# A change to a kernel

A Trainium2 kernel in raw Bass. Each change is traced through the code before it is run; then its result is given, and at the end why.

## The inputs

From the reference program:

~~~python
kernel_name = 'mk_conv_preact_d2_conv_nchw64_r2_24f79a'
~~~

The reference program's inputs, by name, type and shape:

~~~text
x: float32 [32, 32, 56, 56]
L0_conv_w: float32 [32, 32, 3, 3]
L0_conv_gamma: float32 [32]
L0_conv_beta: float32 [32]
L0_conv_bn_mean: float32 [32]
L0_conv_bn_var: float32 [32]
L1_conv_wp_a: float32 [18, 32, 3, 3]
L1_conv_bp_a: float32 [18]
L1_conv_wc_a: float32 [32, 32, 3, 3]
L1_conv_w1_a: float32 [32, 32, 1, 1]
L1_conv_b1_a: float32 [32]
L1_conv_wp_p: float32 [18, 32, 3, 3]
L1_conv_bp_p: float32 [18]
L1_conv_wc_p: float32 [32, 32, 3, 3]
L1_conv_w1_p: float32 [32, 32, 1, 1]
L1_conv_b1_p: float32 [32]
L1_conv_w0: float32 [32, 32, 5, 5]
L1_conv_b0: float32 [32]
~~~

## The kernel

This version passes the check below. Parts that the changes do not touch are left out, as marked.

~~~python
import numpy as np
import concourse.bass as bass
from concourse import mybir
from contextlib import ExitStack
F32 = mybir.dt.float32
BF16 = mybir.dt.bfloat16
U32 = mybir.dt.uint32
ALU = mybir.AluOpType
ACT = mybir.ActivationFunctionType
AX = mybir.AxisListType
B, C, H, W = 32, 32, 56, 56
KW = W // 2 + 1
IMG = H * W
TAPS = 9
NB = 2
QB = 4
NQ = B // QB
# ... lines 18 to 24 stand in the diff
NK = NB * T
SLOTS = 6
NU = NK // SLOTS
# ... lines 28 to 33 stand in the diff
CELL = 4 * C
CG = 4
NG = C // CG
# ... lines 37 to 42 stand in the diff
MAGIC = float(2 ** 23)
PI = float(np.pi)
TWO_PI_HI = 6.28125
TWO_PI_LO = float(2 * np.pi - 6.28125)
# ... lines 47 to 60 stand in the diff
    x1_d = nc.dram_tensor("x1_d", (B * C, IMG), F32, kind="Internal").ap()
    xg_d = nc.dram_tensor("xg_d", (B, C, H, W), F32, kind="Internal").ap()
    table_d = nc.dram_tensor("table_d", (2 * NB * QB * CELLS, CELL), F32, kind="Internal").ap()
    off_d = nc.dram_tensor("off_d", (NB, 128 * T, OFF), F32, kind="Internal").ap()
    point_d = nc.dram_tensor("point_d", (NB, B * H, ROW), F32, kind="Internal").ap()
    def_d = nc.dram_tensor("def_d", (NB, 128 * T * C), F32, kind="Internal").ap()
    table_v = table_d.rearrange("(s x y) k -> s x y k", s=2 * NB * QB, x=TX)
    ctx = ExitStack()
    with ctx:
        def sb(name, shape, dt=F32):
            return ctx.enter_context(nc.sbuf_tensor(name, shape, dt))
        def sem(name):
            return ctx.enter_context(nc.semaphore(name))
# ... lines 74 to 77 left out
        ident = sb("ident", [128, 128])
        base = sb("base", [128, T, OFF])
# ... lines 80 to 90 stand in the diff
        bn_bias = sb("bn_bias", [128, 1])
        small = sb("small", [128, 16])
        stats = sb("stats", [128, 7, 6])
        ones = sb("ones", [128, 128])
        gath = sb("gath", [128, SLOTS, TAPS * CELL])
        idx_slot = sb("idx_slot", [128, SLOTS, TAPS], U32)
        idx_all = sb("idx_all", [128, NK, TAPS], U32)
        wgt = sb("wgt", [128, NK, TAPS, 4])
# ... lines 99 to 105 stand in the diff
            def take(parts, n):
                at[0] += n
# ... lines 108 to 114 stand in the diff
        l_q = take(128, (H + 2) * (W + 2) // 2).bitcast(BF16).rearrange("p (h w) -> p h w", h=H + 2)
# ... lines 116 to 138 stand in the diff
        ps_xt = [ctx.enter_context(nc.psum_tensor(f"ps_xt{i}", [128, 512], F32)) for i in range(HALF)]
        ps_def = ctx.enter_context(nc.psum_tensor("ps_def", [128, 512], F32))
        consts_in = sem("consts_in")
        setup_out = sem("setup_out")
        zeros_ready = sem("zeros_ready")
        turn = [sem("pool_turn"), sem("dve_turn")]
        zeroed = sem("zeroed")
        setup_dve = sem("setup_dve")
        setup_act = sem("setup_act")
        setup_sum = sem("setup_sum")
        stage_open = sem("stage_open")
        front_full = [sem(f"front_full{i}") for i in range(2)]
        front_free = [sem(f"front_free{i}") for i in range(2)]
        back_full = [sem(f"back_full{i}") for i in range(2)]
        back_free = [sem(f"back_free{i}") for i in range(2)]
        x_in = sem("x_in")
# ... lines 155 to 161 left out
        xg_in = sem("xg_in")
# ... lines 163 to 165 left out
        root_ready = sem("root_ready")
        ratio_ready = sem("ratio_ready")
# ... lines 168 to 174 stand in the diff
        x1_in = sem("x1_in")
        angle_ready = sem("angle_ready")
        trig_ready = sem("trig_ready")
        mix_ready = sem("mix_ready")
# ... lines 179 to 190 stand in the diff
        weighted = sem("weighted")
        xo_ready = sem("xo_ready")
# ... lines 193 to 196 left out
        def_out = sem("def_out")
        def wait(eng, s, n):
            if not (isinstance(n, int) and n <= 0):
                eng.wait_ge(s, n)
        def chained(eng, s, per, inst):
            n = [0]
            def link(ins=None):
                if ins is None:
                    assert n[0] == per, (s, n[0], per)
                    return
                n[0] += 1
# ... lines 208 to 222 stand in the diff
            return m * (BACK_FILLS // 2)
        def full(eng, ring, base0, n):
            wait(eng, (front_full if ring is front else back_full)[n % 2], base0 + n // 2 + 1)
            return ring[n % 2]
        def free(eng, ring, base0, n):
# ... lines 228 to 250 stand in the diff
                while m not in pieces and m not in (NU // 2 - 1, NU // 2, NU - 2, NU - 1):
                    m += 1
                mid(q, n, m + 1 - n)
                for name, f, step in pieces.get(m, []):
# ... lines 255 to 272 stand in the diff
            pool.wait_ge(zeroed, NB * QB * 16)
            with pool.Fori(0, NQ) as q:
                with pool.Fori(0, NU) as g:
                    for s in range(SLOTS):
                        pool.wait_ge(idx_ready, q * NK + g * SLOTS + s + 1)
                        pool.sem_inc(turn[0], 1)
# ... lines 279 to 283 left out
        def _(sp):
# ... lines 285 to 287 left out
            for tile, name in loads:
                sl = tuple(slice(None) for _ in tile.shape)
                sp.dma_start(tile[sl], a[name]).then_inc(consts_in, 16)
            sp.dma_start(l_x[:, 0:TAPS * 128], a["w_l0"]).then_inc(consts_in, 16)
            sp.wait_ge(zeros_ready, 1)
            half = NB * QB
            z = l_t[0:half, 0:TY * 2 * C].rearrange("p (y k) -> p y k", y=TY)
            sp.dma_start(table_v[0:half, 0, :, 0:2 * C], z).then_inc(setup_out, 16)
            sp.dma_start(table_v[0:half, H, :, 2 * C:4 * C], z).then_inc(setup_out, 16)
            zt = zeros[0:TX, :].rearrange("p (y k) -> p y k", y=TY)
# ... lines 298 to 375 stand in the diff
                             deform[:, br * T:(br + 1) * T, :].rearrange("p t c -> p (t c)")).then_inc(def_out, 16)
            def mid(q, g, n):
                if isinstance(g, int) and g == NU - 1:
# ... lines 379 to 392 stand in the diff
            pe.wait_ge(setup_dve, 1)
            nc.tensor.matmul(ps_def[:, 0:1], ones[:, :], small[:, 0:1], start=True, stop=True)\
                .then_inc(setup_sum, 1)
# ... lines 396 to 423 left out
            def stage(name, f, step, no):
# ... lines 425 to 439 left out
                elif name[:3] == "fft":
# ... lines 441 to 443 left out
                    if step == 0:
# ... lines 445 to 454 left out
                        for i in range(4):
                            bank = free(pe, front, b0, FK + i)
                            for j in range(4):
                                for r in range(2):
                                    ins = nc.tensor.matmul(
                                        bank[0:PH, j * 4 * KW:(j + 1) * 4 * KW],
# ... lines 461 to 468 stand in the diff
                            for j in range(min(4, KW - 4 * i)):
                                w0 = 4 * i + j
                                ins = nc.tensor.transpose(bank[:, j * PH:(j + 1) * PH],
                                                          s_map[br][:, w0 * C:(w0 + 4) * C], ident[0:PH, 0:PH])
                            ins.then_inc(front_full[(FZ[br] + i) % 2], 1)
# ... lines 474 to 486 stand in the diff
                    b0 = back_base(m)
                    if step == 1:
                        pe.wait_ge(mix_ready, m + 1)
                        for i in range(NG // 2):
                            bank = free(pe, back, b0, BY + i)
# ... lines 492 to 509 left out
                        for i in range(16):
                            bank = free(pe, back, b0, BZ + i)
                            for w0 in range(W_CUTS[i], W_CUTS[i + 1]):
                                j = w0 - W_CUTS[i]
                                ins = nc.tensor.transpose(bank[:, j * PH:(j + 1) * PH],
                                                          k_a[:, w0:w0 + 4, :].rearrange("p w c -> p (w c)"),
                                                          ident[0:PH, 0:PH])
# ... lines 517 to 531 stand in the diff
        def _(act):
            cp = lambda out, in_: nc.scalar.activation(out, in_, ACT.Copy)
            act.wait_ge(consts_in, 16 * 16)
            nc.scalar.activation(sign_w[:, :, :].rearrange("p t o -> p (t o)"), l_x[:, 0:TAPS * 128], ACT.Sign)
            nc.scalar.activation(l_t[:, 1920:1920 + TAPS * 128], l_x[:, 0:TAPS * 128], ACT.Abs).then_inc(setup_act, 1)
# ... lines 537 to 561 left out
            def stage(name, f, step, no):
                if step == 0 and name[:5] != "index":
                    wait(act, stage_open, no)
                if name == "l0":
                    if step == 0:
# ... lines 567 to 569 left out
                        for r in range(RFILLS):
# ... lines 571 to 574 left out
                            act.wait_ge(bn_ready, f * RFILLS + r + 1)
                            act.sem_inc(front_free[r % 2], 1)
# ... lines 577 to 579 left out
                elif name[:3] == "fft":
                    pr = int(name[3])
# ... lines 582 to 588 stand in the diff
                               bank[0:2 * W, 0:8 * H].rearrange("p (m r k) -> p m r k", m=4, r=2))\
                                .then_inc(g_ready, 1)
                            act.wait_ge(g_ready, m * 8 + i + 1)
                            act.sem_inc(front_free[(FX + i) % 2], 1)
                        for i in range(4):
                            bank = full(act, front, b0, FK + i)
                            v = bank[0:PH, 0:16 * KW].rearrange("p (m r k c) -> p r m k c", m=4, r=2, k=KW)
                            for r, dst in ((0, s_re), (1, s_im)):
                                ins = cp(dst.rearrange("p (k c) -> p k c", k=KW)[:, :, i * 8:(i + 1) * 8]
                                         .rearrange("p k (m c) -> p m k c", m=4), v[:, r])
                            ins.then_inc(front_free[(FK + i) % 2], 1)
                        act.wait_ge(front_free[(FK + 3) % 2], b0 + (FK + 3) // 2 + 1)
                        nc.scalar.activation(s_ax, s_re, ACT.Abs)
# ... lines 602 to 617 stand in the diff
                            cp(s_z[:, 4 * i:4 * i + n, :, 2:2 + H],
# ... lines 619 to 624 stand in the diff
                    b0 = back_base(m)
                    if step == 0:
# ... lines 627 to 633 left out
                    if step == 1:
# ... lines 635 to 640 left out
                        for i in range(NG // 2):
# ... lines 642 to 646 left out
                            act.wait_ge(a5_ready, m * (NG // 2) + i + 1)
                            act.sem_inc(back_free[(BA + i) % 2], 1)
                        for i in range(16):
                            bank = full(act, back, b0, BZ + i)
                            w0, w1 = W_CUTS[i], W_CUTS[i + 1]
                            cp(k_z[:, :, 2:2 + H, w0:w1].rearrange("p b h w -> p w b h"),
                               bank[:, 0:(w1 - w0) * PH].rearrange("p (w b h) -> p w b h", w=w1 - w0, b=PB))\
# ... lines 654 to 659 stand in the diff
            v = nc.vector
            dve.wait_ge(setup_act, 1)
            v.memset(zeros, 0.0)
            v.memset(l_t[:, 0:1500 + 420], 0.0).then_inc(zeros_ready, 1)
            v.memset(ones[:, :], 1.0)
            v.tensor_reduce(small[:, 0:1], l_t[:, 1920:1920 + TAPS * 128], AX.X, ALU.add)
            v.tensor_scalar(small[:, 2:3], bnp[:, 3:4], 1e-5, None, ALU.add).then_inc(setup_dve, 1)
# ... lines 667 to 712 left out
            def start():
                for s in range(SLOTS):
                    fill_slot(s, s)
            mid.start = start
            def rstd(link, n_th, f):
                dve.sem_inc(turn[1], 1)
                link(v.bn_aggr(small[:, 10:12], stats[:, :, :].rearrange("p a b -> p (a b)")))
                link(v.tensor_scalar(small[:, 5:6], small[:, 11:12], EPS_GN, None, ALU.add))
                dve.sem_inc(var_ready, 1)
                dve.wait_ge(std_ready, f * 2 + n_th + 1)
                link(v.reciprocal(small[:, 8:9], small[:, 6:7]))
                link(v.tensor_scalar(small[:, 7:8], small[:, 8:9], small[:, 8:9], small[:, 5:6], ALU.mult, ALU.mult))
# ... lines 725 to 731 stand in the diff
                        link = stage.link = chained(dve, chain_l0, DVE_L0, f)
                        v.memset(l_q[:, 0:1, :], 0.0)
# ... lines 734 to 736 left out
                        dve.wait_ge(x_in, f * 16 + 16)
# ... lines 738 to 762 left out
                    dve.sem_inc(xg_ready, 1)
                elif name[:3] == "fft":
                    pr = int(name[3])
# ... lines 766 to 777 stand in the diff
                        v.tensor_tensor(s_tm, s_ax, s_ay, ALU.min)
                        link(v.reciprocal(s_mx, s_mx))
                        v.tensor_tensor(s_at, s_tm, s_mx, ALU.mult).then_inc(ratio_ready, 1)
# ... lines 781 to 788 left out
                        dve.wait_ge(atan_ready, m + 1)
# ... lines 790 to 793 left out
                        link(v.tensor_scalar(s_mx, s_im, 0.0, 0.5, ALU.is_ge, ALU.subtract))
                        link(v.tensor_scalar(s_mx, s_mx, 2.0, None, ALU.mult))
# ... lines 796 to 811 stand in the diff
                    link = chained(dve, chain_idx[br], DVE_IDX - br, f)
                    if br == 0:
                        link(v.tensor_tensor(cell0[:, :], cell_sum[:, :], cell0[:, :], ALU.subtract))
                    dve.wait_ge(off_in, i * 16 + 16)
                    X, Y = slice(0, TAPS), slice(TAPS, OFF)
# ... lines 817 to 835 left out
                    dve.sem_inc(index_done, 1)
                else:
                    pr = int(name[4])
                    m = f * 2 + pr
                    b0 = back_base(m)
                    if step == 0:
# ... lines 842 to 849 stand in the diff
                        link(v.scalar_tensor_tensor(k_ph, k_k, -TWO_PI_HI, k_ph, ALU.mult, ALU.add))
                        link(v.scalar_tensor_tensor(k_ph, k_k, -TWO_PI_LO, k_ph, ALU.mult, ALU.add))
                        v.tensor_scalar(k_ph, k_ph, -PI_BELOW, PI_BELOW, ALU.max, ALU.min).then_inc(angle_ready, 1)
# ... lines 853 to 858 left out
                        for r, t in enumerate((k_cs, k_sn)):
                            p0, p1 = (t[:, i * ROW:(i + 1) * ROW].rearrange("p (w g c) -> p w g c", w=KW, g=NG)
# ... lines 861 to 875 stand in the diff
        k = np.outer(np.arange(n), np.arange(m)) % H
# ... lines 877 to 901 left out
    px = np.arange(128 * T)
# ... lines 903 to 915 left out
def layouts(inputs):
# ... lines 917 to 920 left out
    for b in range(QB):
# ... lines 922 to 929 stand in the diff
        for n in range(TAPS):
            a3, b3 = divmod(n, 3)
            for ch in (n, TAPS + n):
                for dh in range(3):
                    for dw in range(3):
# ... lines 935 to 945 stand in the diff
    for g in range(4):
# ... lines 947 to 953 stand in the diff
    from concourse.bass_utils import run_bass_kernel_spmd
# ... lines 955 to 962 left out
~~~

## The check

Each version is built for the chip and then run in the instruction-level simulator with its race detector on. The run must end, and the outputs must be finite and agree with the reference within bounds. A version can fail by a data race, a semaphore race, a deadlock, NaN or inf, wrong values, a read of memory that it has not written, or a refusal by the build. The simulator fills memory that was never written with NaN and refuses most reads of bytes that still belong to an earlier tile. The race detector takes semaphore waits and drains, with what follows from them, as order. Queue order serves between TensorE's matmuls and transposes, except in the row-tile case below; on another engine it does not order a compute instruction's write after an earlier compute instruction's read, whatever the distance. It also counts as data races, when nothing orders them, two engines on one PSUM bank and 32-partition quadrant, reads included; two matmuls from different row tiles of one tiling mode into one bank and quadrant; and two Pool instructions in which different Q7 cores both read or both write the same 16 partitions, the cores being counted from each operand's start partition. A wait on an engine's compute instruction covers its earlier compute instructions. Most reads of SBUF or PSUM bytes last written under another tensor's name are refused, padding included.

## Change 1, to the kernel above

~~~diff
--- before.py
+++ after.py
@@ -18,7 +18,6 @@
 PB = 2
 PH = PB * H
 ZP = 60
-PO = ZP + H
 SPX = H * KW
 QPX = QB * SPX
 T = -(-QPX // 128)
@@ -28,6 +27,7 @@
 HALF = SLOTS // 2
 OFF = 2 * TAPS
 PT = OFF + C
+PTP = 64
 ROW = KW * C
 TX, TY = H + 1, KW + 1
 CELLS = TX * TY
@@ -37,6 +37,7 @@
 RB = 7
 RFILLS = H // RB
 RPX = RB * W
+CFILLS = RFILLS // 2
 EPS_GN = 1e-5
 EPS_SPEC = 1e-8
 LEVELS = 15.0
@@ -47,14 +48,15 @@
 PI_BELOW = 3.1415925
 L0_FILLS = RFILLS
 KWG = -(-KW // 4)
-OFILLS = 3
-FFT_FILLS = 8 + 4 + NB * (KWG + OFILLS)
+O_COLS = [0, 8, 16, 24, KW]
+OFILLS = len(O_COLS) - 1
+FFT_FILLS = 8 + 4 + NB * (KWG + 2 * OFILLS)
 FRONT_FILLS = L0_FILLS + 2 * FFT_FILLS
 WCOLS = W + 1
 W_CUTS = [round(i * WCOLS / 16) for i in range(17)]
-BACK_FILLS = NG // 2 + NG // 2 + 16 + RFILLS
-DVE_L0, DVE_FFT, DVE_IDX, DVE_BACK = 21, 13, 13, 9
-ACT_FFT, ACT_BACK = 1, 2
+BACK_FILLS = NG // 2 + NG // 2 + 16 + CFILLS
+DVE_L0, DVE_FFT, DVE_IDX, DVE_BACK = 21, 13, 13, 10
+ACT_BACK = 2
 def build(nc, a):
     x_rows = a["x"].rearrange("b c h w -> (b c) (h w)")
     out_rows = a["out"].rearrange("b c h w -> (b c) (h w)")
@@ -80,11 +82,11 @@
         mask = sb("mask", [128, T, TAPS])
         cell0 = sb("cell0", [128, T])
         cell_sum = sb("cell_sum", [128, T])
-        w_off = sb("w_off", [128, NB, 4, PT])
-        b_off = sb("b_off", [PO, NB, PT])
+        w_off = sb("w_off", [128, NB, 4, PTP])
+        b_off = sb("b_off", [2 * PTP, NB])
         w_def = sb("w_def", [3 * C, NB, 3, C])
         w5 = sb("w5", [128, 5, 2, C])
-        b5 = sb("b5", [PB * C, 1])
+        b5 = sb("b5", [2 * PB * C, 1])
         bnp = sb("bnp", [128, 4])
         sign_w = sb("sign_w", [128, TAPS, 128], BF16)
         bn_scale = sb("bn_scale", [128, 1])
@@ -99,7 +101,7 @@
         xo = sb("xo", [128, HALF, TAPS * C])
         xo_t = sb("xo_t", [3 * C, HALF, 3 * 128])
         deform = sb("deform", [128, NK, C])
-        US = 27400
+        US = 22100
         u = sb("u", [128, US])
         def areas():
             at = [0]
@@ -108,7 +110,7 @@
                 assert at[0] <= US, at[0]
                 return u[0:parts, at[0] - n:at[0]]
             return take
-        zeros = u[:, US - TY * CELL:US]
+        zeros = gath[:, :, :].rearrange("p s n -> p (s n)")[:, 0:TY * CELL]
         take = areas()
         l_x, l_t, l_s = take(128, IMG), take(128, IMG), take(128, 2 * RPX)
         l_s = l_s.rearrange("p (i n) -> p i n", i=2)
@@ -116,23 +118,27 @@
         take = areas()
         s_x = take(H, PB * C * W).rearrange("p (b n) -> p b n", b=PB)
         s_g = take(2 * W, 16 * 2 * PH).rearrange("p (g r b k) -> p g r b k", g=16, r=2, b=PB)
-        s_re, s_im, s_ax, s_ay, s_ss, s_sq, s_rt, s_tm, s_mx, s_at, s_sw, s_xn = (
-            take(PH, ROW) for _ in range(12))
+        s_re, s_im = take(PH, ROW), take(PH, ROW)
+        s_ax, s_ay, s_ss, s_sq, s_rt, s_tm, s_mx = (u[0:PH, i * ROW:(i + 1) * ROW] for i in range(7))
+        assert 7 * ROW <= PB * C * W + 16 * 2 * PH
+        s_at, s_sw, s_xn = (take(PH, ROW) for _ in range(3))
         s_map = [take(PH, 32 * C) for _ in range(NB)]
         s_z = take(128, KW * PB * ZP).rearrange("p (w b h) -> p w b h", w=KW, b=PB)
-        s_off = [take(PO, KW * OFF).rearrange("p (w o) -> p w o", w=KW) for _ in range(NB)]
-        s_pt = [take(PO, ROW).rearrange("p (w o) -> p w o", w=KW) for _ in range(NB)]
-        take = areas()
-        n_off = take(128, T * OFF).rearrange("p (t o) -> p t o", t=T)
-        n_pos, n_fl, n_gt = (take(128, T * OFF).rearrange("p (t o) -> p t o", t=T) for _ in range(3))
-        n_w1, n_w0 = (take(128, T * OFF).rearrange("p (t o) -> p t o", t=T) for _ in range(2))
-        n_id = take(128, T * TAPS).rearrange("p (t o) -> p t o", t=T)
+        s_zr = s_z.rearrange("p w b h -> p (w b) h")
+        s_t = take(2 * PTP, OFILLS * 4 * PH).rearrange("p (i n) -> p i n", i=OFILLS)
+        s_off = [take(PH, KW * OFF).rearrange("p (w o) -> p w o", w=KW) for _ in range(NB)]
+        s_pt = [take(PH, ROW).rearrange("p (w o) -> p w o", w=KW) for _ in range(NB)]
+        n_area = sb("n_area", [128, 6, T, OFF])
+        n_off, n_pos, n_fl, n_gt, n_w1, n_w0 = (n_area[:, i] for i in range(6))
+        n_id = sb("n_id", [128, T, TAPS])[:, :, :]
         take = areas()
         k_am, k_ph, k_k, k_sn, k_cs = (take(PH, 2 * ROW) for _ in range(5))
+        k_z = u[:, 0:PB * 60 * WCOLS].rearrange("p (b h w) -> p b h w", b=PB, h=60)
+        assert PB * 60 * WCOLS <= 5 * 2 * ROW
+        k_o = u[0:PB * C, 5 * 2 * ROW:5 * 2 * ROW + IMG]
         k_ri = take(PH, 2 * ROW).rearrange("p (r g n) -> p r g n", r=2, g=NG)
         k_y = take(CG * KW, NG * 2 * PH).rearrange("p (g n) -> p g n", g=NG)
         k_a = take(PH, 60 * C).rearrange("p (w c) -> p w c", w=60)
-        k_z = take(128, PB * 60 * WCOLS).rearrange("p (b h w) -> p b h w", b=PB, h=60)
         k_x = take(PB * C, IMG)
         front = [ctx.enter_context(nc.psum_tensor(f"front{i}", [128, 512], F32)) for i in range(2)]
         back = [ctx.enter_context(nc.psum_tensor(f"back{i}", [128, 512], F32)) for i in range(2)]
@@ -168,7 +174,9 @@
         atan_ready = sem("atan_ready")
         map_ready = [sem("amp_ready"), sem("pha_ready")]
         z_ready = sem("z_ready")
-        spec_out = sem("spec_out")
+        t_ready = sem("t_ready")
+        table_out = [sem("table_out0"), sem("table_out1")]
+        off_out = [sem("off_out0"), sem("off_out1")]
         off_in = sem("off_in")
         index_done = sem("index_done")
         parts_in = sem("parts_in")
@@ -179,12 +187,13 @@
         y_ready = sem("y_ready")
         a5_ready = sem("a5_ready")
         z5_ready = sem("z5_ready")
+        conv_ready = sem("conv_ready")
+        sum_ready = sem("sum_ready")
         out_stored = sem("out_stored")
         chain_l0 = sem("chain_l0")
         chain_fft = sem("chain_fft")
         chain_idx = [sem("chain_idx0"), sem("chain_idx1")]
         chain_back = sem("chain_back")
-        achain_fft = sem("achain_fft")
         achain_back = sem("achain_back")
         gathered = [sem(f"gathered{i}") for i in range(SLOTS)]
         idx_ready = sem("idx_ready")
@@ -208,15 +217,16 @@
                 ins.then_inc(s, 1)
                 eng.wait_ge(s, inst * per + n[0])
             return link
-        FIRST_STAGES = 4
         def stage_no(q, name):
-            order = {"index1": 0, "back0": 1, "back1": 2, "l0": 3, "fft0": 4, "fft1": 5, "index0": 6}
-            n = order[name]
-            if isinstance(q, int) and q < 0:
-                return {"l0": 0, "fft0": 1, "fft1": 2, "index0": 3}[name]
-            if isinstance(q, int) and q == 0:
-                return FIRST_STAGES + (0 if name == "index1" else n - 2)
-            return q * 7 + (FIRST_STAGES + 5 - 7) + n
+            order = ("back0", "back1", "l0", "fft0", "fft1")
+            if name not in order:
+                return None
+            n = order.index(name)
+            if isinstance(q, int) and q <= 0:
+                return 3 * (q + 1) + n - 2
+            if isinstance(q, int) and q == NQ:
+                return 5 * NQ - 2 + n
+            return q * 5 + 1 + n
         def fft_base(f, pr):
             return f * (FRONT_FILLS // 2) + L0_FILLS // 2 + pr * (FFT_FILLS // 2)
         def back_base(m):
@@ -228,23 +238,26 @@
             wait(eng, (front_free if ring is front else back_free)[n % 2], base0 + n // 2)
             return ring[n % 2]
         FX, FK = 0, 8
-        FZ = [12, 12 + KWG + OFILLS]
-        FO = [12 + KWG, 12 + 2 * KWG + OFILLS]
+        FZ = [12 + br * (KWG + 2 * OFILLS) for br in range(NB)]
+        FO = [n + KWG for n in FZ]
+        FT = [n + OFILLS for n in FO]
         BY, BA, BZ, BO = 0, NG // 2, NG, NG + 16
-        O_CUTS = [0, 10, 20, KW]
         def walk(q, has_back, has_front, mid, stage):
             pieces = {0: [("index1", q, 0)]}
             if has_back:
+                pieces[0] += [("back0", q - 1, 0)]
+                pieces[1] = [("back0", q - 1, 1)]
+                pieces[2] = [("back0", q - 1, 2)]
+                pieces[3] = [("back0", q - 1, 3), ("back1", q - 1, 0)]
+                pieces[4] = [("back1", q - 1, 1)]
+                pieces[5] = [("back1", q - 1, 2)]
+                pieces[6] = [("back1", q - 1, 3)]
+            if has_front:
+                pieces[7] = [("l0", q + 1, 0), ("l0", q + 1, 1)]
                 for pr in range(2):
-                    for s in range(3):
-                        pieces[1 + 3 * pr + s] = [(f"back{pr}", q - 1, s)]
-            if has_front:
-                pieces[7] = [("l0", q + 1, 0)]
-                pieces[8] = [("l0", q + 1, 1)]
-                for pr in range(2):
-                    for s in range(2):
-                        pieces[9 + 2 * pr + s] = [(f"fft{pr}", q + 1, s)]
-                pieces[13] = [("index0", q + 1, 0)]
+                    for s in range(4):
+                        pieces[8 + 4 * pr + s] = [(f"fft{pr}", q + 1, s)]
+                pieces[15] += [("index0", q + 1, 0)]
             n = 0
             while n < NU:
                 m = n
@@ -255,18 +268,18 @@
                     stage(name, f, step, stage_no(q, name))
                 n = m + 1
         def program(eng, mid, stage):
-            for name, steps in (("l0", 2), ("fft0", 2), ("fft1", 2), ("index0", 1)):
+            for name, steps in (("l0", 2), ("fft0", 4), ("fft1", 3), ("index0", 1)):
                 for s in range(steps):
                     stage(name, 0, s, stage_no(-1, name))
-            if eng is not None:
-                mid.start()
+            mid.start()
+            stage("fft1", 0, 3, stage_no(-1, "fft1"))
             walk(0, False, True, mid, stage)
-            with (eng or nc.sync).Fori(1, NQ - 1) as q:
+            with eng.Fori(1, NQ - 1) as q:
                 walk(q, True, True, mid, stage)
             walk(NQ - 1, True, False, mid, stage)
             for pr in range(2):
-                for s in range(3):
-                    stage(f"back{pr}", NQ - 1, s, 7 * (NQ - 1) + 5 + pr)
+                for s in range(4):
+                    stage(f"back{pr}", NQ - 1, s, stage_no(NQ, f"back{pr}"))
         block = ctx.enter_context(nc.Block())
         @block.gpsimd
         def _(pool):
@@ -298,78 +311,86 @@
             for i in range(half):
                 sp.dma_start(table_v[half + i], zt).then_inc(zeroed, 16)
             pad = (128 * T - QPX)
-            sp.dma_start(off_d[:, QPX:, :], l_t[0:NB * pad, 0:OFF].rearrange("p o -> p o")).then_inc(setup_out, 16)
+            sp.dma_start(off_d[:, QPX:, :], l_t[0:NB * pad, 0:OFF]).then_inc(setup_out, 16)
             sp.wait_ge(setup_out, 48)
             def stage(name, f, step, no):
-                if step:
-                    return
                 if name == "l0":
-                    if isinstance(f, int) and f == 0:
-                        sp.wait_ge(setup_sum, 1)
-                    sp.dma_start(l_x, x_rows[bass.ds(f * 128, 128), :]).then_inc(x_in, 16)
+                    if step == 0:
+                        if isinstance(f, int) and f == 0:
+                            sp.wait_ge(setup_sum, 1)
+                        sp.dma_start(l_x, x_rows[bass.ds(f * 128, 128), :]).then_inc(x_in, 16)
+                        return
                     sp.wait_ge(x1_ready, f * RFILLS + RFILLS)
                     sp.dma_start(x1_d[bass.ds(f * 128, 128), :], l_x).then_inc(l0_out, 16)
                     sp.wait_ge(xg_ready, f + 1)
                     sp.dma_start(xg_d[bass.ds(f * QB, QB)].rearrange("b c h w -> (b c) (h w)"), l_t)\
                         .then_inc(l0_out, 16)
                     sp.wait_ge(l0_out, f * 32 + 32)
-                    if isinstance(f, int) and f == 0:
-                        sp.wait_ge(zeroed, NB * QB * 16)
+                    sp.sem_inc(stage_open, 1)
                 elif name[:3] == "fft":
                     pr = int(name[3])
                     m = f * 2 + pr
                     b0 = f * QB + pr * PB
-                    for b in range(PB):
-                        sp.dma_start(s_x[:, b, :].rearrange("p (c w) -> p c w", c=C),
-                                     xg_d[bass.ds(b0 + b, 1)].rearrange("b c h w -> h (b c) w"))\
-                            .then_inc(xg_in, 16)
-                    for br in range(NB):
-                        sp.wait_ge(map_ready[br], m + 1)
+                    if step == 0:
                         for b in range(PB):
-                            for half in range(2):
-                                for par in range(2):
-                                    lo = (par + 1) * C
-                                    src = s_map[br][b * H:(b + 1) * H, lo:lo + (TY // 2) * 2 * C]
-                                    dst = table_v[bass.ds((f % 2) * (NB * QB) + (br * QB + pr * PB + b), 1), 1 - half:1 - half + H, par::2,
-                                                  half * 2 * C:(half + 1) * 2 * C]
-                                    sp.dma_start(dst.rearrange("s x y k -> (s x) y k"),
-                                                 src.rearrange("p (j k) -> p j k", j=TY // 2))\
-                                        .then_inc(spec_out, 16)
-                    for br in range(NB):
-                        last = FO[br] + OFILLS - 1
+                            sp.dma_start(s_x[:, b, :].rearrange("p (c w) -> p c w", c=C),
+                                         xg_d[bass.ds(b0 + b, 1)].rearrange("b c h w -> h (b c) w"))\
+                                .then_inc(xg_in, 16)
+                    elif step == 1:
+                        for br in range(NB):
+                            sp.wait_ge(map_ready[br], m + 1)
+                            for b in range(PB):
+                                table = (f % 2) * (NB * QB) + (br * QB + pr * PB + b)
+                                for half in range(2):
+                                    for par in range(2):
+                                        lo = (par + 1) * C
+                                        src = s_map[br][b * H:(b + 1) * H, lo:lo + (TY // 2) * 2 * C]
+                                        dst = table_v[bass.ds(table, 1), 1 - half:1 - half + H, par::2,
+                                                      half * 2 * C:(half + 1) * 2 * C]
+                                        sp.dma_start(dst.rearrange("s x y k -> (s x) y k"),
+                                                     src.rearrange("p (j k) -> p j k", j=TY // 2))\
+                                            .then_inc(table_out[br], 16)
+                    else:
+                        br = step - 2
+                        last = FT[br] + OFILLS - 1
                         sp.wait_ge(front_free[last % 2], fft_base(f, pr) + last // 2 + 1)
-                        for b in range(PB):
-                            px = (pr * PB + b) * SPX
-                            sp.dma_start(off_d[br, px:px + SPX, :].rearrange("(p w) o -> p w o", w=KW),
-                                         s_off[br][b * ZP:b * ZP + H]).then_inc(spec_out, 16)
-                            sp.dma_start(point_d[br, bass.ds((b0 + b) * H, H), :]
-                                         .rearrange("p (w o) -> p w o", w=KW),
-                                         s_pt[br][b * ZP:b * ZP + H]).then_inc(spec_out, 16)
-                    per = 16 * (NB * 8 + NB * 4)
-                    sp.wait_ge(spec_out, m * per + per)
+                        px = pr * PB * SPX
+                        sp.dma_start(off_d[br, px:px + PB * SPX, :].rearrange("(p w) o -> p w o", w=KW),
+                                     s_off[br]).then_inc(off_out[br], 16)
+                        sp.dma_start(point_d[br, bass.ds(b0 * H, PH), :].rearrange("p (w o) -> p w o", w=KW),
+                                     s_pt[br]).then_inc(off_out[br], 16)
+                        if step == 3:
+                            for i in range(NB):
+                                sp.wait_ge(table_out[i], m * 128 + 128)
+                                sp.wait_ge(off_out[i], m * 32 + 32)
+                            sp.sem_inc(stage_open, 1)
                 elif name[:5] == "index":
                     br = int(name[5])
                     i = f * 2 + br
+                    sp.wait_ge(table_out[br], f * 256 + 256)
+                    sp.wait_ge(off_out[br], f * 64 + 64)
+                    wait(sp, index_done, i)
                     sp.dma_start(n_off, off_d[br].rearrange("(p t) o -> p t o", t=T)).then_inc(off_in, 16)
-                    sp.wait_ge(index_done, i + 1)
+                    sp.wait_ge(off_in, i * 16 + 16)
                 else:
                     pr = int(name[4])
                     m = f * 2 + pr
-                    r0 = f * (QB * H) + pr * PH
-                    wait(sp, def_out, f * 32 + 32)
-                    sp.dma_start(k_am[:, 0:ROW], point_d[0, bass.ds(r0, PH), :]).then_inc(parts_in, 16)
-                    sp.dma_start(k_ph[:, ROW:], point_d[1, bass.ds(r0, PH), :]).then_inc(parts_in, 16)
-                    lo = pr * PB * SPX * C
-                    for br, dst in ((0, k_am[:, ROW:]), (1, k_ph[:, 0:ROW])):
-                        sp.dma_start(dst, def_d[br, lo:lo + PH * ROW].rearrange("(p n) -> p n", p=PH))\
-                            .then_inc(parts_in, 16)
                     rows = f * 128 + pr * PB * C
-                    sp.dma_start(k_x, x1_d[bass.ds(rows, PB * C), :]).then_inc(x1_in, 16)
-                    last = BO + RFILLS - 1
-                    sp.wait_ge(back_free[last % 2], back_base(m) + last // 2 + 1)
-                    sp.dma_start(out_rows[bass.ds(rows, PB * C), :], k_x).then_inc(out_stored, 16)
-                    sp.wait_ge(out_stored, m * 16 + 16)
-                sp.sem_inc(stage_open, 1)
+                    if step == 0:
+                        r0 = f * (QB * H) + pr * PH
+                        sp.wait_ge(def_out, f * 32 + 32)
+                        sp.dma_start(k_am[:, 0:ROW], point_d[0, bass.ds(r0, PH), :]).then_inc(parts_in, 16)
+                        sp.dma_start(k_ph[:, ROW:], point_d[1, bass.ds(r0, PH), :]).then_inc(parts_in, 16)
+                        lo = pr * PB * SPX * C
+                        for br, dst in ((0, k_am[:, ROW:]), (1, k_ph[:, 0:ROW])):
+                            sp.dma_start(dst, def_d[br, lo:lo + PH * ROW].rearrange("(p n) -> p n", p=PH))\
+                                .then_inc(parts_in, 16)
+                        sp.dma_start(k_x, x1_d[bass.ds(rows, PB * C), :]).then_inc(x1_in, 16)
+                    elif step == 3:
+                        sp.wait_ge(sum_ready, m + 1)
+                        sp.dma_start(out_rows[bass.ds(rows, PB * C), :], k_x).then_inc(out_stored, 16)
+                        sp.wait_ge(out_stored, m * 16 + 16)
+                        sp.sem_inc(stage_open, 1)
             def store_deform(q, br):
                 sp.wait_ge(def_ready, q * (2 * NU) + (br + 1) * (NU))
                 sp.dma_start(def_d[br].rearrange("(p n) -> p n", p=128),
@@ -379,14 +400,7 @@
                     store_deform(q, 0)
                     store_deform(q, 1)
             mid.start = lambda: None
-            for name in ("l0", "fft0", "fft1", "index0"):
-                stage(name, 0, 0, 0)
-            walk(0, False, True, mid, stage)
-            with sp.Fori(1, NQ - 1) as q:
-                walk(q, True, True, mid, stage)
-            walk(NQ - 1, True, False, mid, stage)
-            for pr in range(2):
-                stage(f"back{pr}", NQ - 1, 0, 0)
+            program(sp, mid, stage)
         @block.tensor
         def _(pe):
             pe.wait_ge(consts_in, 16 * 16)
@@ -461,8 +475,8 @@
                                         s_g[:, i * 4 + j, r].rearrange("p b k -> p (b k)"), f2[:, r, :],
                                         start=(r == 0), stop=(r == 1))
                             ins.then_inc(front_full[(FK + i) % 2], 1)
-                        return
-                    for br in range(NB):
+                    if step >= 2:
+                        br = step - 2
                         pe.wait_ge(map_ready[br], m + 1)
                         for i in range(KWG):
                             bank = free(pe, front, b0, FZ[br] + i)
@@ -474,13 +488,22 @@
                         pe.wait_ge(z_ready, m * (NB * KWG) + (br + 1) * KWG)
                         for i in range(OFILLS):
                             bank = free(pe, front, b0, FO[br] + i)
-                            for w0 in range(O_CUTS[i], O_CUTS[i + 1]):
-                                j = w0 - O_CUTS[i]
-                                for e in range(4):
-                                    ins = nc.tensor.matmul(bank[0:PO, j * PT:(j + 1) * PT],
-                                                           s_z[:, w0].rearrange("p b h -> p (b h)")[:, e:e + PO], w_off[:, br, e, :],
-                                                           start=(e == 0), stop=(e == 3))
+                            lo, hi = O_COLS[i], O_COLS[i + 1]
+                            groups = ((lo, lo + 4), (lo + 4, hi))
+                            for e in range(4):
+                                for c2, (w0, w1) in enumerate(groups):
+                                    ins = nc.tensor.matmul(
+                                        bank[c2 * PTP:(c2 + 1) * PTP, 0:(w1 - w0) * PH], w_off[:, br, e, :],
+                                        s_zr[:, w0 * PB:w1 * PB, e:e + H], start=(e == 0), stop=(e == 3))
                             ins.then_inc(front_full[(FO[br] + i) % 2], 1)
+                        pe.wait_ge(t_ready, m * (NB * OFILLS) + (br + 1) * OFILLS)
+                        for i in range(OFILLS):
+                            bank = free(pe, front, b0, FT[br] + i)
+                            for n in range(4):
+                                k = 2 * PTP if O_COLS[i] + 4 + n < O_COLS[i + 1] else PTP
+                                ins = nc.tensor.transpose(bank[0:PH, n * 2 * PTP:n * 2 * PTP + k],
+                                                          s_t[0:k, i, n * PH:(n + 1) * PH], ident[0:k, 0:k])
+                            ins.then_inc(front_full[(FT[br] + i) % 2], 1)
                 elif name[:4] == "back":
                     pr = int(name[4])
                     m = f * 2 + pr
@@ -517,15 +540,17 @@
                             ins.then_inc(back_full[(BZ + i) % 2], 1)
                     if step == 2:
                         pe.wait_ge(z5_ready, m * 16 + 16)
-                        for r in range(RFILLS):
+                        for r in range(CFILLS):
                             bank = free(pe, back, b0, BO + r)
-                            for b in range(PB):
-                                for dh in range(5):
-                                    for s in range(2):
-                                        ins = nc.tensor.matmul(
-                                            bank[b * C:(b + 1) * C, 0:RPX], w5[:, dh, s, :],
-                                            k_z[:, b, r * RB + dh:(r + 1) * RB + dh, s:s + W],
-                                            start=(dh == 0 and s == 0), stop=(dh == 4 and s == 1))
+                            for dh in range(5):
+                                for s in range(2):
+                                    for hh in range(2):
+                                        for b in range(PB):
+                                            row = (2 * r + hh) * RB + dh
+                                            ins = nc.tensor.matmul(
+                                                bank[(hh * PB + b) * C:(hh * PB + b + 1) * C, 0:RPX],
+                                                w5[:, dh, s, :], k_z[:, b, row:row + RB, s:s + W],
+                                                start=(dh == 0 and s == 0), stop=(dh == 4 and s == 1))
                             ins.then_inc(back_full[(BO + r) % 2], 1)
             program(pe, mid, stage)
         @block.scalar
@@ -582,7 +607,6 @@
                     m = f * 2 + pr
                     b0 = fft_base(f, pr)
                     if step == 0:
-                        link = chained(act, achain_fft, ACT_FFT, m)
                         for i in range(8):
                             bank = full(act, front, b0, FX + i)
                             cp(s_g[:, (i % 4) * 4:(i % 4) * 4 + 4, :, i // 4, :],
@@ -602,16 +626,13 @@
                         nc.scalar.activation(s_ay, s_im, ACT.Abs)
                         nc.scalar.activation(s_ss, s_re, ACT.Square)
                         nc.scalar.activation(s_sq, s_im, ACT.Square).then_inc(polar_ready, 1)
+                    elif step == 1:
                         act.wait_ge(ss_ready, m + 1)
                         nc.scalar.activation(s_rt, s_ss, ACT.Sqrt).then_inc(root_ready, 1)
                         act.wait_ge(ratio_ready, m + 1)
-                        link(nc.scalar.activation(s_at, s_at, ACT.Arctan))
-                        link()
-                        act.sem_inc(atan_ready, 1)
-                        return
-                    for br in range(NB):
-                        if br == 1:
-                            full(act, front, b0, FO[0] + OFILLS - 1)
+                        nc.scalar.activation(s_at, s_at, ACT.Arctan).then_inc(atan_ready, 1)
+                    else:
+                        br = step - 2
                         for i in range(KWG):
                             bank = full(act, front, b0, FZ[br] + i)
                             n = min(4, KW - 4 * i)
@@ -619,6 +640,28 @@
                                bank[:, 0:n * PH].rearrange("p (m b h) -> p m b h", m=n, b=PB)).then_inc(z_ready, 1)
                             act.wait_ge(z_ready, m * (NB * KWG) + br * KWG + i + 1)
                             act.sem_inc(front_free[(FZ[br] + i) % 2], 1)
+                        for i in range(OFILLS):
+                            bank = full(act, front, b0, FO[br] + i)
+                            last_half = (O_COLS[i + 1] - O_COLS[i] - 4) * PH
+                            if last_half == 4 * PH:
+                                ins = nc.scalar.activation(s_t[:, i, :], bank[:, 0:4 * PH], ACT.Identity,
+                                                           bias=b_off[:, br:br + 1])
+                            else:
+                                nc.scalar.activation(s_t[0:PTP, i, :], bank[0:PTP, 0:4 * PH], ACT.Identity,
+                                                     bias=b_off[0:PTP, br:br + 1])
+                                ins = nc.scalar.activation(s_t[PTP:, i, 0:last_half], bank[PTP:, 0:last_half],
+                                                           ACT.Identity, bias=b_off[PTP:, br:br + 1])
+                            ins.then_inc(t_ready, 1)
+                            act.wait_ge(t_ready, m * (NB * OFILLS) + br * OFILLS + i + 1)
+                            act.sem_inc(front_free[(FO[br] + i) % 2], 1)
+                        for i in range(OFILLS):
+                            bank = full(act, front, b0, FT[br] + i)
+                            ps = bank[0:PH, :].rearrange("p (n g o) -> p g n o", n=4, g=2)
+                            for c2 in range(2):
+                                lo, hi = O_COLS[i] + 4 * c2, min(O_COLS[i] + 4 * c2 + 4, O_COLS[i + 1])
+                                cp(s_off[br][:, lo:hi, :], ps[:, c2, 0:hi - lo, 0:OFF])
+                                ins = cp(s_pt[br][:, lo:hi, :], ps[:, c2, 0:hi - lo, OFF:PT])
+                            ins.then_inc(front_free[(FT[br] + i) % 2], 1)
                 elif name[:4] == "back":
                     pr = int(name[4])
                     m = f * 2 + pr
@@ -654,6 +697,16 @@
                                 .then_inc(z5_ready, 1)
                             act.wait_ge(z5_ready, m * 16 + i + 1)
                             act.sem_inc(back_free[(BZ + i) % 2], 1)
+                    if step == 2:
+                        for r in range(CFILLS):
+                            bank = full(act, back, b0, BO + r)
+                            for hh in range(2):
+                                part = slice(hh * PB * C, (hh + 1) * PB * C)
+                                ins = nc.scalar.activation(k_o[:, (2 * r + hh) * RPX:(2 * r + hh + 1) * RPX],
+                                                           bank[part, 0:RPX], ACT.Identity, bias=b5[part, :])
+                            ins.then_inc(conv_ready, 1)
+                            act.wait_ge(conv_ready, m * CFILLS + r + 1)
+                            act.sem_inc(back_free[(BO + r) % 2], 1)
             program(act, mid, stage)
         @block.vector
         def _(dve):
@@ -725,7 +778,7 @@
                 link(v.tensor_scalar(small[:, 7:8], small[:, 7:8], -0.5, 1.5, ALU.mult, ALU.add))
                 link(v.tensor_tensor(small[:, 8:9], small[:, 8:9], small[:, 7:8], ALU.mult))
             def stage(name, f, step, no):
-                if step == 0:
+                if step == 0 and name[:5] != "index":
                     wait(dve, stage_open, no)
                 if name == "l0":
                     if step == 0:
@@ -766,12 +819,14 @@
                     m = f * 2 + pr
                     b0 = fft_base(f, pr)
                     if step == 0:
-                        link = chained(dve, chain_fft, DVE_FFT, m)
+                        stage.link = chained(dve, chain_fft, DVE_FFT, m)
                         for br in range(NB):
                             v.memset(s_map[br][:, 0:2 * C], 0.0)
                             v.memset(s_map[br][:, 31 * C:], 0.0)
                         v.memset(s_z[:, :, :, 0:2], 0.0)
                         v.memset(s_z[:, :, :, 58:60], 0.0)
+                    elif step == 1:
+                        link = stage.link
                         dve.wait_ge(polar_ready, m + 1)
                         v.tensor_tensor(s_ss, s_ss, s_sq, ALU.add).then_inc(ss_ready, 1)
                         link(v.scalar_tensor_tensor(s_mx, s_ax, 1e-30, s_ay, ALU.max, ALU.max))
@@ -796,16 +851,6 @@
                         link(v.tensor_tensor(s_map[1][:, 2 * C:(2 + KW) * C], s_at, s_mx, ALU.mult))
                         link()
                         dve.sem_inc(map_ready[1], 1)
-                        return
-                    for br in range(NB):
-                        for i in range(OFILLS):
-                            bank = full(dve, front, b0, FO[br] + i)
-                            lo, hi = O_CUTS[i], O_CUTS[i + 1]
-                            ps = bank[0:PO, 0:(hi - lo) * PT].rearrange("p (w o) -> p w o", o=PT)
-                            bias = b_off[:, br, :].unsqueeze(1).broadcast_to([PO, hi - lo, PT])
-                            v.tensor_tensor(s_off[br][:, lo:hi, :], ps[:, :, 0:OFF], bias[:, :, 0:OFF], ALU.add)
-                            v.tensor_tensor(s_pt[br][:, lo:hi, :], ps[:, :, OFF:PT], bias[:, :, OFF:PT], ALU.add)\
-                                .then_inc(front_free[(FO[br] + i) % 2], 1)
                 elif name[:5] == "index":
                     br = int(name[5])
                     i = f * 2 + br
@@ -842,8 +887,6 @@
                         link = chained(dve, chain_back, DVE_BACK, m)
                         v.memset(k_a[:, 0:2, :], 0.0)
                         v.memset(k_a[:, 2 + W:, :], 0.0)
-                        v.memset(k_z[:, :, 0:2, :], 0.0)
-                        v.memset(k_z[:, :, 2 + H:, :], 0.0)
                         dve.wait_ge(parts_in, m * 64 + 64)
                         link(v.tensor_scalar(k_k, k_ph, 1 / (2 * PI), 1.5 * MAGIC, ALU.mult, ALU.add))
                         link(v.tensor_scalar(k_k, k_k, 1.5 * MAGIC, None, ALU.subtract))
@@ -861,15 +904,14 @@
                                       for i in range(2))
                             ins = v.tensor_tensor(k_ri[:, r].rearrange("p g (w c) -> p w g c", w=KW), p0, p1, ALU.add)
                         link(ins)
+                        v.memset(k_z[:, :, 0:2, :], 0.0)
+                        link(v.memset(k_z[:, :, 2 + H:, :], 0.0))
+                        link()
                         dve.sem_inc(mix_ready, 1)
-                        link()
-                    if step == 2:
+                    if step == 3:
                         dve.wait_ge(x1_in, m * 16 + 16)
-                        for r in range(RFILLS):
-                            bank = full(dve, back, b0, BO + r)
-                            part = k_x[:, r * RPX:(r + 1) * RPX]
-                            v.scalar_tensor_tensor(part, bank[0:PB * C, 0:RPX], b5[:, 0:1], part, ALU.add, ALU.add)\
-                                .then_inc(back_free[(BO + r) % 2], 1)
+                        dve.wait_ge(conv_ready, m * CFILLS + CFILLS)
+                        v.tensor_tensor(k_x, k_x, k_o, ALU.add).then_inc(sum_ready, 1)
             program(dve, mid, stage)
 def constants():
     def trig(n, m):
@@ -922,8 +964,8 @@
         w_l0[b, :, :, :, b, :] = w.transpose(1, 2, 3, 0)
     out["w_l0"] = w_l0.reshape(128, TAPS * 128)
     out["bnp"] = np.stack([np.tile(f["L0_conv_" + n], QB) for n in ("gamma", "beta", "bn_mean", "bn_var")], 1)
-    w_off = np.zeros((4, C, NB, 4, PT), np.float32)
-    b_off = np.zeros((PO, NB, PT), np.float32)
+    w_off = np.zeros((4, C, NB, 4, PTP), np.float32)
+    b_off = np.zeros((2, PTP, NB), np.float32)
     w_def = np.zeros((3, C, NB, 3, C), np.float32)
     for br, s in enumerate("ap"):
         wp, w1, wc = f["L1_conv_wp_" + s], f["L1_conv_w1_" + s], f["L1_conv_wc_" + s]
@@ -935,11 +977,11 @@
                         e, g = dh - 1 - (a3 == 2) + 2, dw - 1 - (b3 == 2) + 2
                         w_off[g, :, br, e, ch] = wp[ch, :, dh, dw]
             w_def[b3, :, br, a3, :] = wc[:, :, (a3 + 1) % 3, (b3 + 1) % 3].T
-        w_off[2, :, br, 2, OFF:] = w1[:, :, 0, 0].T
-        b_off[:, br, 0:OFF] = f["L1_conv_bp_" + s]
-        b_off[:, br, OFF:] = f["L1_conv_b1_" + s]
-    out["w_off"] = w_off.reshape(128, NB, 4, PT)
-    out["b_off"] = b_off
+        w_off[2, :, br, 2, OFF:PT] = w1[:, :, 0, 0].T
+        b_off[:, 0:OFF, br] = f["L1_conv_bp_" + s]
+        b_off[:, OFF:PT, br] = f["L1_conv_b1_" + s]
+    out["w_off"] = w_off.reshape(128, NB, 4, PTP)
+    out["b_off"] = b_off.reshape(2 * PTP, NB)
     out["w_def"] = w_def.reshape(3 * C, NB, 3, C)
     w5 = np.zeros((4, C, 5, 2, C), np.float32)
     w0 = f["L1_conv_w0"]
@@ -947,7 +989,7 @@
         w5[g, :, :, 0, :] = w0[:, :, :, g].transpose(1, 2, 0)
     w5[3, :, :, 1, :] = w0[:, :, :, 4].transpose(1, 2, 0)
     out["w5"] = w5.reshape(128, 5, 2, C)
-    out["b5"] = np.tile(f["L1_conv_b0"], PB).reshape(PB * C, 1)
+    out["b5"] = np.tile(f["L1_conv_b0"], 2 * PB).reshape(2 * PB * C, 1)
     return {k: np.ascontiguousarray(v) for k, v in out.items()}
 def kernel(**inputs):
     import concourse.bacc as bacc
~~~

### Trace

1. Hunks in order:
   - Constants: `PO` goes. `PTP=64`, `CFILLS=4`, `O_COLS=[0,8,16,24,29]`, `OFILLS=4` and `FFT_FILLS=12+2*(8+8)=44` arrive. `BACK_FILLS=28`, `DVE_BACK=10`.
   - SBUF: `w_off`, `b_off` and `b5` reshaped, `US` 27400 to 22100, `zeros` moved into `gath`. Polar buffers overlay `s_x`/`s_g`, `s_t` is new, index buffers get their own tensors, `k_z`/`k_o` are overlaid.
   - Semaphores: `spec_out` split into `table_out`/`off_out`; `t_ready`, `conv_ready`, `sum_ready` new; `achain_fft` gone.
   - Schedule: `stage_no`, `walk`, `program`, and the SP stages split into steps.
   - PE: the offset conv gives channels on partitions and is transposed back; the 5x5 conv uses four quadrants.
   - ACT: evacuates `FO`, `FT` and `BO`.
   - DVE: step split, `k_z` memset moved, one final add. Host arrays follow.

2. Space inside `u`. FFT: 3584+3584=7168; two `ROW`=928 give 9024; three more, 11808; maps, 13856; `s_z` 3480, 17336; `s_t` 1792, 19128; `s_off` 1044, 20172; `s_pt` 1856, 22028, below 22100. Back: 9280+1856+1792+1920+3136=17984. SBUF change: +22032 (`n_area`) +1836 (`n_id`) +448 −392 −21200 = +2724 bytes. The printed tensors sum to about 193220 bytes of the about 212,800 usable. The constants of lines 74-77 are unseen, with about 19 KB left for them.

3. `zeros` in `gath`: could gathers overwrite it while the table DMAs read it? `pool.wait_ge(zeroed, NB * QB * 16)` precedes all gathers. The 3840 elements fit in 6912. DVE's memset comes before `zeros_ready`, carried by a later DVE instruction.

4. SP lost its own `zeroed` wait, and the zero DMAs write tables 8..15, which f=1 rewrites. Those rewrites follow `map_ready` of f=1, issued by DVE after `mid(0, 0..7)`. That work uses gathered data, and the gathers follow Pool's `zeroed` wait. The lines of `mid` are left out, but it cannot weight slots that were not gathered.

5. `stage_no` against SP's increments (`l0`, `fft`, `back` one each, `index` none). Start: 0, 1, 2. q=0: 3, 4, 5. q=1: `back0` gets 6, and six have been made. q=7: 36, from 6+6*5. Tail: 38, 39, after two more. The numbers match. `index` gets None; ACT and DVE skip the wait for it. PE's opening lines are left out.

6. Ring counts. l0 has 8 fills, so `fft_base = f*48+4+pr*22`. `FZ=[12,28]`, `FO=[20,36]`, `FT=[24,40]`, last fill 43, all 44 used. SP waits fills 27 and 43: odd bank, base+14 and base+22. Back: 4+4+16+4=28, base `m*14`. Can an ACT sequencer increment overtake an attached one? Every `act.sem_inc` on a ring follows a wait on a newer ACT instruction, so the earlier attached ones have fired.

7. FFT overlay. `s_ax`..`s_mx` cover 0..6496, inside `s_x` and `s_g`. ACT writes them after `full` of fill 11, so PE has finished reading both; ACT's own `s_g` writes were waited through `g_ready`. DVE writes `s_mx`/`s_tm` after `polar_ready`. The next `s_x` DMA follows SP's waits on both maps, both `FT` ends and all stores.

8. Offset conv. M=64 outputs at partitions 0 and 64, N up to 448, rhs `e:e+56` within 60. Both groups are open in one bank, so does one `start` clear the other's bits? The Trainium skill's PSUM page says the clear is per bank and 32-partition quadrant; quadrants {0,1} and {2,3} are disjoint. K=128 means one row tile. Rows 50..63 receive zeros from the padded weights.

9. `s_t` and its transposes. For i=3 ACT writes 64 rows by 448 and upper rows by 112 columns. PE uses k=128 only for n=0 (28<29), else 64, so nothing unwritten is read. Output is [112, n*128+k], 512 columns at most. ACT picks g=c2 and n=0..hi-lo, for i=3 columns 24..28 and 28..29: w=lo+4g+n, exactly as written. Reusing `s_t` or `s_z` for br=1 follows ACT's `full` on every `FO` and `FT` fill of br=0.

10. Stores. `off_d[br, px:px+3248]` split by 29 gives 112 rows in b,h order, matching `s_off`. `table_out` rises 8*16=128 per m and `off_out` 32. Both are fully waited at step 3 before the next m issues, so no mixed count arises. `index0` waits 256 and 64 for f, which need only `fft1` steps 1 and 2. In the prologue those steps come before it, so there is no circular wait.

11. Index buffers no longer guarded by `stage_open`. SP waits `index_done >= i` before refilling `n_off`, and DVE waits `off_in` before using it. That also orders DVE's rewrites after its previous index reads. `cell0` is updated before `off_in`, but behind DVE's earlier waited chain. The end of the chain, lines 817-835, is left out.

12. Back overlay. The `k_z` memset hits `k_am`..: `link(ins)` first completes the mixing reads. The second memset is linked, making ten, then `mix_ready` is raised, so PE and hence ACT follow. `k_z` ends at 6840. `k_o` spans 9280..12416 over `k_ri` and `k_y`. ACT writes it after `full(BO)`, hence after PE's earlier reads and `y_ready`. All 3136 columns are written by 8*392.

13. 5x5 conv: the top row is 7*7+4, ending at 60, within `k_z`. Four M=32 groups start at 0, 32, 64, 96, one per quadrant, so interleaved starts do not disturb each other. ACT reads partitions 64..127 with `b5[part]` into partitions 0..63; starts are quadrant aligned. `b5` has 128 rows of host data.

14. Final add. DVE waits `x1_in` and `conv_ready = 4m+4`. SP waits `sum_ready`, stores and waits, then opens the next stage. `back1` step 0 in the same piece therefore overwrites `k_am`, `k_z` and `k_x` after PE, ACT and DVE are done. `def_d` of the next q is stored after `back1` consumed it.

15. `walk` splits for q=0: m=0, 7, 8..15, 16. For the last q: 0..6, 7, 8, 15, 16. SP's `g == NU - 1` gets a mid of its own each time. `index0` after mid 15 still precedes mid 16.

16. No fault follows from the printed lines. The riskiest new access is `k_z` laid over the live mixing buffers, closed by `link(ins)` before its memsets and `mix_ready` after them. The lost `zeroed` wait is second, covered through Pool and DVE. The forecast is a pass, with some risk in unseen lines.

Verdict before the run: it passes the check (chance of passing: 80 in 100).

### Result

The version passed the check.

## Why change 1 passed

A near version failed with a data race:

~~~text
PsumBankConflict: PSUM bank conflict (core 0): PE WRITE(front0) and the earlier PE WRITE(front0) both use PSUM bank 0, partitions 0-31, and nothing orders them: the earlier instruction is PE instruction #202 and engine PE is only synchronized with PE instructions through #198. PSUM collision: two Tensor Engine matmuls from different row tiles (stationary operands at SBUF partitions 0 and 64, tiling mode 64x128) write the same PSUM bank quadrant (partitions 0-111 and 0-111) without ordering. The PE array runs different row tiles of one tiling mode concurrently; on trn2 this is NRT error 1004 (PSUM_COLLISION) at 4 or more fp32 columns per matmul and silently wrong sums at 1-2 columns.
[cut]
~~~

From that version to this one (the hunks that bear on the fault; 2 others are left out):

~~~diff
--- before.py
+++ after.py
@@ -51,7 +51,5 @@
 O_COLS = [0, 8, 16, 24, KW]
 OFILLS = len(O_COLS) - 1
-T_COLS = [0, 10, 20, KW]
-TFILLS = len(T_COLS) - 1
-FFT_FILLS = 8 + 4 + NB * (KWG + OFILLS + TFILLS)
+FFT_FILLS = 8 + 4 + NB * (KWG + 2 * OFILLS)
 FRONT_FILLS = L0_FILLS + 2 * FFT_FILLS
 WCOLS = W + 1
@@ -500,11 +498,10 @@
                             ins.then_inc(front_full[(FO[br] + i) % 2], 1)
                         pe.wait_ge(t_ready, m * (NB * OFILLS) + (br + 1) * OFILLS)
-                        for i in range(TFILLS):
+                        for i in range(OFILLS):
                             bank = free(pe, front, b0, FT[br] + i)
-                            for w0 in range(T_COLS[i], T_COLS[i + 1]):
-                                c2, j, n = w0 // 4 % 2, w0 - T_COLS[i], w0 % 4
-                                ch = slice(c2 * PTP, c2 * PTP + PT)
-                                ins = nc.tensor.transpose(bank[0:PH, j * PT:(j + 1) * PT],
-                                                          s_t[ch, w0 // 8, n * PH:(n + 1) * PH], ident[ch, ch])
+                            for n in range(4):
+                                k = 2 * PTP if O_COLS[i] + 4 + n < O_COLS[i + 1] else PTP
+                                ins = nc.tensor.transpose(bank[0:PH, n * 2 * PTP:n * 2 * PTP + k],
+                                                          s_t[0:k, i, n * PH:(n + 1) * PH], ident[0:k, 0:k])
                             ins.then_inc(front_full[(FT[br] + i) % 2], 1)
                 elif name[:4] == "back":
@@ -658,10 +655,12 @@
                             act.wait_ge(t_ready, m * (NB * OFILLS) + br * OFILLS + i + 1)
                             act.sem_inc(front_free[(FO[br] + i) % 2], 1)
-                        for i in range(TFILLS):
+                        for i in range(OFILLS):
                             bank = full(act, front, b0, FT[br] + i)
-                            lo, hi = T_COLS[i], T_COLS[i + 1]
-                            ps = bank[0:PH, 0:(hi - lo) * PT].rearrange("p (w o) -> p w o", o=PT)
-                            cp(s_off[br][:, lo:hi, :], ps[:, :, 0:OFF])
-                            cp(s_pt[br][:, lo:hi, :], ps[:, :, OFF:PT]).then_inc(front_free[(FT[br] + i) % 2], 1)
+                            ps = bank[0:PH, :].rearrange("p (n g o) -> p g n o", n=4, g=2)
+                            for c2 in range(2):
+                                lo, hi = O_COLS[i] + 4 * c2, min(O_COLS[i] + 4 * c2 + 4, O_COLS[i + 1])
+                                cp(s_off[br][:, lo:hi, :], ps[:, c2, 0:hi - lo, 0:OFF])
+                                ins = cp(s_pt[br][:, lo:hi, :], ps[:, c2, 0:hi - lo, OFF:PT])
+                            ins.then_inc(front_free[(FT[br] + i) % 2], 1)
                 elif name[:4] == "back":
                     pr = int(name[4])
~~~

The place where this could most easily have broken is the transpose back from `s_t`, where channels of two column groups sit at partitions 0 and 64 and end in one `front` bank. The rule comes from both the message and the Trainium skill's PSUM page: queue order does not protect two TensorE writes from different row tiles of one tiling mode into one bank and quadrant.

The near version transposed `s_t[ch, w0 // 8, ...]` with `ch = slice(c2 * PTP, c2 * PTP + PT)`. In its first fill, columns 0 to 3 read from partition 0 and columns 4 to 7 from partition 64, each over 50 rows, all into partitions 0-111. That fits the message: stationary operands at 0 and 64, mode 64x128. The message names #202 as the earlier of the two writes and #198 as the last PE instruction that the later write is ordered behind; it does not number the later write. Likely #202 is the transpose of column 3, the last with `c2 = 0` before the first with `c2 = 1`.

Here every transpose reads `s_t[0:k, i, n * PH:(n + 1) * PH]` with `k` 128 or 64. All start at partition 0, so no transpose lies in the row tile at 64. One `k = 128` transpose moves both groups, and ACT separates them with `"p (n g o) -> p g n o"`. The offset matmuls put outputs at 0 and 64 but contract over all 128 partitions, so only their column tiles differ.

On a chip. No chip run of this version is shown, and a pass in the simulator leaves that open.

The trace in hindsight. The forecast was right. Recounting confirms 22028 of 22100, +2724 and 193220 bytes, `FT=[24,40]`, stage numbers 36, 38 and 39, and `k_z` ending at 6840. Step 8 settled the row tiles of the offset matmuls ("K=128 means one row tile"). Step 9 recounted `k` and the layout of the transposes correctly but did not ask about their row tiles, which is where the near version failed; what closes it is that every transpose reads `s_t` from row 0, which the code shows and the step does not state. Steps 4 and 11 rested in part on left-out lines of `mid` and the index chain; the pass settles them for the simulator. Its second candidate, the lost `zeroed` wait, is no fault in this version.

To carry over. When a change packs data at partitions 0 and 64 and then transposes or multiplies it into one PSUM bank, list the start partition and row count of each stationary operand: different row tiles of one tiling mode into one bank and quadrant need an order that the TensorE queue does not give.
